# A change to a kernel

A Trainium2 kernel in Tile for eight cores. Each change is traced through the code before it is run; then its result is given, and at the end why.

## The inputs

From the reference program:

~~~python
kernel_name = 'mk_seq_postln_d1_jaxref_r8_d86d16'
_drawn_inputs = setup_float32
def setup_float32(seed: int=0):
    np.random.seed(seed)
    _w = jnp.asarray
    def _L0_attn_setup():
        import jax, jax.numpy as jnp
        import numpy as np
        B, S, D_IN, D_H = (8, 512, 128, 128)
        def _uniform(k, shape, bound):
            return jax.random.uniform(k, shape, jnp.float32, -bound, bound)
        def log_g(v):
            return jnp.where(v >= 0, jnp.log(jnp.where(v >= 0, v + 0.5, 1.0)), -jax.nn.softplus(-v))
        key = jax.random.key(0)
        ks = jax.random.split(key, 5)
        stdv = 1.0 / np.sqrt(D_IN)
        x = jax.random.normal(ks[0], (B, S, D_IN), jnp.float32)
        Wz = _uniform(ks[1], (D_H, D_IN), stdv)
        bz = _uniform(ks[2], (D_H,), stdv)
        Wh = _uniform(ks[3], (D_H, D_IN), stdv)
        bh = _uniform(ks[4], (D_H,), stdv)
        return {'x': x, 'Wz': Wz, 'bz': bz, 'Wh': Wh, 'bh': bh}
    _L0_attn_in = _L0_attn_setup()
    def _L0_ffn_setup():
        import jax, jax.numpy as jnp
        import numpy as np
        B, T, E, C, H, G = (2, 256, 8, 128, 256, 16)
        key = jax.random.key(0)
        ks = jax.random.split(key, 7)
        return {'hidden_states': jax.random.normal(ks[0], (B, T, C), jnp.float32), 'w_red': jax.random.normal(ks[1], (C, G), jnp.float32) * 0.02, 'wg': jax.random.normal(ks[2], (E, G), jnp.float32), 'W1': jax.random.normal(ks[3], (E, C, H), jnp.float32) * 0.02, 'b1': jax.random.normal(ks[4], (E, H), jnp.float32) * 0.02, 'W2': jax.random.normal(ks[5], (E, H, C), jnp.float32) * 0.02, 'b2': jax.random.normal(ks[6], (E, C), jnp.float32) * 0.02}
    _L0_ffn_in = _L0_ffn_setup()
    _d = {'L0_attn_x': _L0_attn_in['x'], 'L0_attn_Wz': _L0_attn_in['Wz'], 'L0_attn_bz': _L0_attn_in['bz'], 'L0_attn_Wh': _L0_attn_in['Wh'], 'L0_attn_bh': _L0_attn_in['bh'], 'L0_ffn_w_red': _L0_ffn_in['w_red'], 'L0_ffn_wg': _L0_ffn_in['wg'], 'L0_ffn_W1': _L0_ffn_in['W1'], 'L0_ffn_b1': _L0_ffn_in['b1'], 'L0_ffn_W2': _L0_ffn_in['W2'], 'L0_ffn_b2': _L0_ffn_in['b2']}
    _x0 = _d['L0_attn_x']
    _d['L0_attn_x'] = jax.random.normal(jax.random.fold_in(jax.random.key(0), 1), (8, 512, 128), dtype=_x0.dtype)
    del _x0
    return _d
def setup_float32(seed=0):
    import zlib
    import numpy as np
    out = dict(_drawn_inputs(seed))
    spreads = {}
    factors = {'L0_attn_bz': 8.0,
     'L0_ffn_w_red': 8.0,
     'L0_ffn_wg': 8.0,
     'L0_ffn_W1': 8.0,
     'L0_ffn_b1': 8.0,
     'L0_ffn_W2': 8.0,
     'L0_ffn_b2': 8.0}
    for name, (base, spread) in spreads.items():
        noise = np.random.default_rng([zlib.crc32(name.encode()), seed]).standard_normal(out[name].shape)
        drawn = base * np.exp(spread * noise) if base else spread * noise
        out[name] = jnp.asarray(drawn.astype(out[name].dtype))
    for name, factor in factors.items():
        out[name] = (out[name] * factor).astype(out[name].dtype)
    return out
def setup_inputs():
    return {k: jnp.asarray(v).astype(jnp.bfloat16) for k, v in setup_float32(0).items()}
~~~

## The kernel

This version passes the check below.

~~~python
from concourse import mybir
F32 = mybir.dt.float32
BF16 = mybir.dt.bfloat16
U32 = mybir.dt.uint32
ALU = mybir.AluOpType
ACTF = mybir.ActivationFunctionType
AX = mybir.AxisListType
EPS = 1e-5
BIG = 1e30
def input_shard_spec():
    return {"L0_attn_x": (("core_a", "core_b", "hbm"), None, None)}
def kernel(tc, ins, outs):
    nc = tc.nc
    x = ins["L0_attn_x"]
    Wz, bz, Wh, bh = (ins["L0_attn_" + k] for k in ("Wz", "bz", "Wh", "bh"))
    w_red, wg, W1, b1, W2, b2 = (
        ins["L0_ffn_" + k] for k in ("w_red", "wg", "W1", "b1", "W2", "b2")
    )
    out = outs[0]
    with tc.sbuf_pool(name="sb", bufs=1) as sb, tc.psum_pool(name="ps", bufs=1) as ps:
        xin = sb.tile([128, 2, 2, 128], BF16, name="xin")
        xr = x[0, :, :].rearrange("(h p j) c -> h p j c", h=2, j=2)
        wzh = sb.tile([128, 2, 128], BF16, name="wzh")
        bias = sb.tile([128, 2], BF16, name="bias")
        wred = sb.tile([128, 16], BF16, name="wred")
        wgs = sb.tile([8, 16], BF16, name="wgs")
        w1 = sb.tile([128, 8, 128, 2], BF16, name="w1")
        w2 = sb.tile([128, 8, 2, 128], BF16, name="w2")
        b1s = sb.tile([8, 256], BF16, name="b1s")
        b2s = sb.tile([8, 128], BF16, name="b2s")
        nc.sync.dma_start(out=xin[:, 0], in_=xr[0])
        nc.scalar.dma_start(out=wzh[:, 0], in_=Wz[:, :])
        nc.scalar.dma_start(out=wzh[:, 1], in_=Wh[:, :])
        nc.sync.dma_start(out=xin[:, 1], in_=xr[1])
        nc.gpsimd.dma_start(out=bias[:, 0:1], in_=bz[:].rearrange("(p o) -> p o", o=1))
        nc.gpsimd.dma_start(out=bias[:, 1:2], in_=bh[:].rearrange("(p o) -> p o", o=1))
        nc.sync.dma_start(out=wgs[:], in_=wg[:, :])
        nc.sync.dma_start(out=wred[:], in_=w_red[:, :])
        nc.sync.dma_start(
            out=w1[:].rearrange("c e q k -> c e (q k)"), in_=W1[:, :, :].rearrange("e c h -> c e h")
        )
        nc.sync.dma_start(
            out=w2[:].rearrange("q e k c -> q e (k c)"),
            in_=W2[:, :, :].rearrange("e (q k) c -> q e (k c)", k=2),
        )
        nc.gpsimd.dma_start(out=b1s[:], in_=b1[:, :])
        nc.gpsimd.dma_start(out=b2s[:], in_=b2[:, :])
        ident = sb.tile([128, 128], BF16, name="ident")
        nc.vector.memset(ident[:], 1.0)
        nc.gpsimd.affine_select(
            out=ident[:], in_=ident[:], compare_op=ALU.is_equal, fill=0.0, base=0,
            pattern=[[-1, 128]], channel_multiplier=1,
        )
        identf = sb.tile([8, 8], F32, name="identf")
        nc.vector.tensor_copy(identf[:], ident[0:8, 0:8])
        iota8 = sb.tile([128, 8], F32, name="iota8")
        nc.gpsimd.iota(iota8[:], pattern=[[1, 8]], base=0, channel_multiplier=0,
                       allow_small_or_imprecise_dtypes=True)
        cb = sb.tile([128, 152], BF16, name="cb")
        nc.vector.tensor_scalar(cb[:, 0:128], ident[:], -1.0 / 128, None, ALU.add)
        cf = sb.tile([128, 136], F32, name="cf")
        nc.vector.tensor_scalar(cf[:, 0:128], cb[:, 0:128], 0.25, None, ALU.mult)
        mhalf = sb.tile([128, 2], F32, name="mhalf")
        nc.vector.memset(mhalf[:], -0.5)
        onehot = sb.tile([128, 4, 128], BF16, name="onehot")
        nc.gpsimd.memset(onehot[:], 0.0)
        b1a = sb.tile([128, 4, 128, 2], BF16, name="b1a")
        nc.gpsimd.memset(b1a[:], 0.0)
        b2a = sb.tile([128, 2, 128], BF16, name="b2a")
        nc.gpsimd.memset(b2a[:], 0.0)
        bsc = sb.tile([128, 3], F32, name="bsc")
        nc.vector.tensor_scalar(bsc[:, 0:2], bias[:], 0.5, None, ALU.mult)
        nc.vector.tensor_scalar(bsc[:, 2:3], bias[:, 1:2], 2.0, None, ALU.mult)
        pw = ps.tile([128, 2, 128], BF16, name="pw", tag="m", bufs=2)
        nc.tensor.transpose(pw[:, 0], wzh[:, 0], ident[:])
        nc.tensor.transpose(pw[:, 1], wzh[:, 1], ident[:])
        wT = sb.tile([128, 2, 128], BF16, name="wT")
        nc.vector.tensor_copy(wT[:, 0], pw[:, 0])
        nc.vector.tensor_scalar(wT[:, 1], pw[:, 1], 2.0, None, ALU.mult)
        xT = sb.tile([128, 2, 128, 2], BF16, name="xT")
        H = sb.tile([128, 2, 128, 2], F32, name="H")
        def front(h):
            px = ps.tile([128, 2, 128], BF16, name=f"px{h}", tag="m", bufs=2)
            for j in range(2):
                nc.tensor.transpose(px[:, j], xin[:, h, j], ident[:])
            nc.vector.tensor_copy(xT[:, h], px[:].rearrange("d j p -> d p j"))
            kp = ps.tile([128, 2, 256], F32, name=f"kp{h}", tag="m", bufs=2)
            rhs = xT[:, h].rearrange("d p j -> d (p j)")
            nc.tensor.matmul(kp[:, 0], lhsT=wT[:, 0], rhs=rhs, start=True, stop=True)
            nc.tensor.matmul(kp[:, 1], lhsT=wT[:, 1], rhs=rhs, start=True, stop=True)
            t = sb.tile([128, 256], F32, name=f"t{h}")
            t2 = sb.tile([128, 256], F32, name=f"t2{h}")
            u = sb.tile([128, 256], F32, name=f"u{h}")
            a = sb.tile([128, 256], F32, name=f"a{h}")
            tp = sb.tile([128, 256], F32, name=f"tp{h}")
            b = sb.tile([128, 256], F32, name=f"b{h}")
            nc.scalar.activation(t2[:], kp[:, 1], ACTF.Tanh, bias=bsc[:, 1:2], scale=0.25)
            nc.scalar.activation(t[:], kp[:, 0], ACTF.Tanh, bias=bsc[:, 0:1], scale=0.5)
            nc.vector.scalar_tensor_tensor(u[:], kp[:, 1], bsc[:, 2:3], t2[:], ALU.add, ALU.max)
            nc.vector.tensor_scalar(a[:], t[:], -0.5, 0.5, ALU.mult, ALU.add)
            nc.vector.tensor_scalar(tp[:], t[:], 1.0, None, ALU.add)
            nc.vector.scalar_tensor_tensor(b[:], u[:], 1.0, tp[:], ALU.add, ALU.mult)
            init = 2.0 if h == 0 else H[:, 0, 127, 1:2]
            nc.vector.tensor_tensor_scan(
                H[:, h].rearrange("d p j -> d (p j)"), a[:], b[:], init, ALU.mult, ALU.add
            )
        def router_weights():
            sq = sb.tile([8, 16], F32, name="wgsq")
            ssq = sb.tile([8, 1], F32, name="wgssq")
            nc.vector.tensor_tensor(sq[:], wgs[:], wgs[:], ALU.mult)
            nc.vector.tensor_reduce(ssq[:], sq[:], AX.X, ALU.add)
            nc.vector.tensor_scalar(ssq[:], ssq[:], 1e-8, None, ALU.max)
            inv = sb.tile([8, 1], F32, name="wginv")
            nc.gpsimd.tensor_tensor(inv[:], ssq[:], mhalf[0:8, 0:1], ALU.pow)
            wgn = sb.tile([8, 16], F32, name="wgn")
            nc.vector.tensor_scalar(wgn[:], wgs[:], inv[:, 0:1], None, ALU.mult)
            pg = ps.tile([16, 8], F32, name="pg", tag="m", bufs=2)
            nc.tensor.transpose(pg[:], wgn[:], identf[:])
            wgT = sb.tile([16, 8], F32, name="wgT")
            nc.vector.tensor_copy(wgT[:], pg[:])
            pr = ps.tile([16, 128], F32, name="pr", tag="m", bufs=2)
            nc.tensor.matmul(pr[:], lhsT=wred[:], rhs=cb[:, 0:128], start=True, stop=True)
            wrT = sb.tile([16, 128], F32, name="wrT")
            nc.vector.tensor_copy(wrT[:], pr[:])
            pwr = ps.tile([128, 8], F32, name="pwr", tag="m", bufs=2)
            nc.tensor.matmul(pwr[:], lhsT=wrT[:], rhs=wgT[:], start=True, stop=True)
            nc.vector.tensor_scalar(cf[:, 128:136], pwr[:], 0.25, None, ALU.mult)
            r1 = sb.tile([128, 8], F32, name="r1")
            r2 = sb.tile([128, 8], F32, name="r2")
            nc.vector.tensor_copy(cb[:, 128:136], pwr[:])
            nc.vector.tensor_tensor(r1[:], pwr[:], cb[:, 128:136], ALU.subtract)
            nc.vector.tensor_copy(cb[:, 136:144], r1[:])
            nc.vector.tensor_tensor(r2[:], r1[:], cb[:, 136:144], ALU.subtract)
            nc.vector.tensor_copy(cb[:, 144:152], r2[:])
        def expert_bias():
            mp = sb.tile([8, 4], F32, name="mp")
            nb = sb.tile([8, 4], F32, name="nb")
            ms = sb.tile([8, 2], F32, name="ms")
            nc.vector.tensor_tensor(mp[:], ident[0:8, 0:4], ident[0:8, 4:8], ALU.add)
            nc.vector.tensor_scalar(nb[:], mp[:], -1.0, BIG, ALU.add, ALU.mult)
            nc.vector.tensor_reduce(ms[:], identf[:].rearrange("e (s p) -> e s p", s=2), AX.X, ALU.add)
            for p in range(4):
                nc.vector.tensor_scalar(
                    b1a[0:8, p].rearrange("e q k -> e (q k)"), b1s[:],
                    mp[:, p : p + 1], nb[:, p : p + 1], ALU.mult, ALU.add,
                )
            for s in range(2):
                nc.vector.tensor_scalar(b2a[0:8, s], b2s[:], ms[:, s : s + 1], None, ALU.mult)
        every = [sb.tile([128, 8, 256], BF16, name=f"every{h}") for h in range(2)]
        ots = []
        def back(h):
            psy = ps.tile([128, 2, 136], F32, name=f"psy{h}", tag="m", bufs=2)
            ssq = sb.tile([128, 2], F32, name=f"ssq{h}")
            junk = sb.tile([128, 2, 128], F32, name=f"junk{h}")
            rstd = sb.tile([128, 2], F32, name=f"rstd{h}")
            mx = sb.tile([128, 2, 8], F32, name=f"mx{h}")
            ix = sb.tile([128, 2, 8], U32, name=f"ix{h}")
            m = sb.tile([128, 2, 2], F32, name=f"msk{h}")
            D = sb.tile([128, 2, 2, 128], BF16, name=f"D{h}")
            x1 = sb.tile([128, 2, 128], BF16, name=f"x1{h}")
            for j in range(2):
                y = psy[:, j]
                nc.tensor.matmul(y, lhsT=H[:, h, :, j], rhs=cf[:], start=True, stop=False)
                xl = xT[:, h, :, j]
                nc.tensor.matmul(y, lhsT=xl, rhs=cb[:, 0:136], start=False, stop=False)
                nc.tensor.matmul(psy[:, j, 128:136], lhsT=xl, rhs=cb[:, 136:144], start=False, stop=False)
                nc.tensor.matmul(psy[:, j, 128:136], lhsT=xl, rhs=cb[:, 144:152], start=False, stop=True)
            for j in range(2):
                nc.scalar.activation(
                    junk[:, j], psy[:, j, 0:128], ACTF.Square, scale=128.0 ** -0.5,
                    accum_out=ssq[:, j : j + 1],
                )
            nc.vector.tensor_scalar(rstd[:], ssq[:], EPS, None, ALU.add)
            nc.gpsimd.tensor_tensor(rstd[:], rstd[:], mhalf[:], ALU.pow)
            for j in range(2):
                lg = psy[:, j, 128:136]
                nc.vector.max(mx[:, j], lg)
                nc.vector.max_index(ix[:, j], mx[:, j], lg)
                nc.vector.tensor_scalar(m[:, j, 0:1], ix[:, j, 0:1], 4.0, None, ALU.is_lt)
                nc.vector.tensor_scalar(m[:, j, 1:2], ix[:, j, 0:1], 4.0, None, ALU.is_ge)
                nc.vector.tensor_scalar(onehot[:, 2 * h + j, 0:8], iota8[:], ix[:, j, 0:1], None, ALU.is_equal)
                for s in range(2):
                    nc.vector.tensor_scalar(D[:, j, s], ident[:], m[:, j, s : s + 1], None, ALU.mult)
            for j in range(2):
                nc.vector.tensor_scalar(x1[:, j], psy[:, j, 0:128], rstd[:, j : j + 1], None, ALU.mult)
            nh = sb.tile([128, 2], F32, name=f"nh{h}")
            bi = sb.tile([128, 2], F32, name=f"bi{h}")
            th = sb.tile([128, 2, 8], F32, name=f"th{h}")
            sr = sb.tile([128, 2], F32, name=f"sr{h}")
            w = sb.tile([128, 2, 2], F32, name=f"w{h}")
            nc.vector.tensor_scalar(nh[:], rstd[:], -0.5, None, ALU.mult)
            nc.vector.scalar_tensor_tensor(bi[:], mx[:, :, 0], -1.0, nh[:], ALU.mult, ALU.mult)
            for j in range(2):
                nc.scalar.activation(th[:, j], psy[:, j, 128:136], ACTF.Tanh,
                                     bias=bi[:, j : j + 1], scale=nh[:, j : j + 1])
            nc.vector.tensor_scalar(th[:], th[:], 1.0, None, ALU.add)
            nc.vector.reciprocal(th[:], th[:])
            nc.vector.tensor_reduce(sr[:], th[:], AX.X, ALU.add)
            nc.vector.tensor_scalar(sr[:], sr[:], 2.0, -8.0, ALU.mult, ALU.add)
            nc.vector.reciprocal(sr[:], sr[:])
            for j in range(2):
                nc.vector.tensor_scalar(w[:, j], m[:, j], sr[:, j : j + 1], None, ALU.mult)
            psx = ps.tile([128, 2, 2, 128], F32, name=f"psx{h}", tag="m", bufs=2)
            pso = ps.tile([128, 2, 128], F32, name=f"pso{h}", tag="m", bufs=2)
            xm = sb.tile([128, 2, 256], BF16, name=f"xm{h}")
            oh = sb.tile([128, 256], BF16, name=f"oh{h}")
            for j in range(2):
                nc.tensor.matmul(pso[:, j], lhsT=onehot[:, 2 * h + j], rhs=ident[:], start=True, stop=True)
            nc.scalar.copy(oh[:], pso[:].rearrange("e j t -> e (j t)"))
            for j in range(2):
                nc.tensor.matmul(psx[:, j], lhsT=x1[:, j], rhs=D[:, j].rearrange("t s u -> t (s u)"),
                                 start=True, stop=True)
            nc.vector.tensor_copy(xm[:, 0].rearrange("c (j t) -> c j t", j=2), psx[:, :, 0])
            nc.scalar.copy(xm[:, 1].rearrange("c (j t) -> c j t", j=2), psx[:, :, 1])
            gh = sb.tile([128, 8, 256], BF16, name=f"gh{h}")
            for q in range(2):
                p1 = ps.tile([128, 4, 256], F32, name=f"p1{h}{q}", tag="p1", bufs=2)
                for i in range(4):
                    p, k = 2 * q + i // 2, i % 2
                    nc.tensor.matmul(p1[:, i], lhsT=b1a[:, p, :, k], rhs=oh[:], start=True, stop=False)
                    nc.tensor.matmul(p1[:, i], lhsT=w1[:, p, :, k], rhs=xm[:, 0], start=False, stop=False)
                    nc.tensor.matmul(p1[:, i], lhsT=w1[:, 4 + p, :, k], rhs=xm[:, 1], start=False, stop=True)
                nc.scalar.activation(
                    gh[:, 4 * q : 4 * q + 4].rearrange("a i t -> a (i t)"),
                    p1[:].rearrange("a i t -> a (i t)"), ACTF.Gelu,
                )
            z = sb.tile([128, 2, 128], F32, name=f"z{h}")
            mv = sb.tile([128, 2, 2], F32, name=f"mv{h}")
            st = sb.tile([128, 2, 6], F32, name=f"st{h}")
            r2 = sb.tile([128, 2], F32, name=f"rs2{h}")
            ot = sb.tile([128, 256], BF16, name=f"ot{h}")
            for j in range(2):
                p2 = ps.tile([128, 2, 128], F32, name=f"p2{h}{j}", tag="p2", bufs=2)
                js = slice(j * 128, (j + 1) * 128)
                nc.tensor.matmul(p2[:], lhsT=oh[:, js], rhs=b2a[:], start=True, stop=False)
                for i in range(8):
                    p, k = i // 2, i % 2
                    nc.tensor.matmul(p2[:], lhsT=gh[:, i, js], rhs=w2[:, p::4, k, :],
                                     start=False, stop=(i == 7))
                nc.vector.scalar_tensor_tensor(z[:, j], p2[:, 0], w[:, j, 0:1], x1[:, j], ALU.mult, ALU.add)
                nc.vector.scalar_tensor_tensor(z[:, j], p2[:, 1], w[:, j, 1:2], z[:, j], ALU.mult, ALU.add)
                nc.vector.bn_stats(st[:, j], z[:, j])
                nc.vector.bn_aggr(mv[:, j], st[:, j])
            nc.vector.tensor_scalar(r2[:], mv[:, :, 1], EPS, None, ALU.add)
            nc.gpsimd.tensor_tensor(r2[:], r2[:], mhalf[:], ALU.pow)
            for j in range(2):
                nc.vector.tensor_scalar(ot[:, j * 128 : (j + 1) * 128], z[:, j], mv[:, j, 0:1],
                                        r2[:, j : j + 1], ALU.subtract, ALU.mult)
            ots.append(ot)
        front(0)
        router_weights()
        front(1)
        expert_bias()
        outr = out[:, :, :].rearrange("r (h p j) c -> h p r (j c)", h=2, j=2)
        with tc.collective(
            replica_groups=[list(range(8))], shared_outs=[every[0][:], every[1][:]], sems=2
        ) as cc:
            for h in range(2):
                back(h)
                cc.remote_dma_broadcast_einops(
                    every[h][:], ots[h][:], remote_sem=cc.sems[h], repeat="R p f -> S p R f"
                )
                cc.wait_inc(cc.sems[h], 16, acquire=[every[h][:]])
                nc.sync.dma_start(out=outr[h], in_=every[h][:])
~~~

## The check

Each version is built for the chip and then run in the instruction-level simulator with its race detector on. The run must end, and the outputs must be finite and agree with the reference within bounds. A version can fail by a data race, a semaphore race, a deadlock, NaN or inf, wrong values, a read of memory that it has not written, or a refusal by the build. The simulator fills memory that was never written with NaN and refuses most reads of bytes that still belong to an earlier tile. Tile gives a tile its slot at its first write; tiles of one tag take their slots in the order in which the code first writes them, while other ready work may be reordered; a deadlock over slots is found when the kernel is built. The race detector takes semaphore waits and drains, with what follows from them, as order. Queue order serves between TensorE's matmuls and transposes, except in the row-tile case below; on another engine it does not order a compute instruction's write after an earlier compute instruction's read, whatever the distance. It also counts as data races, when nothing orders them, two engines on one PSUM bank and 32-partition quadrant, reads included; two matmuls from different row tiles of one tiling mode into one bank and quadrant; and two Pool instructions in which different Q7 cores both read or both write the same 16 partitions, the cores being counted from each operand's start partition. A wait on an engine's compute instruction covers its earlier compute instructions. Most reads of SBUF or PSUM bytes last written under another tensor's name are refused, padding included.

## Change 1, to the kernel above

~~~diff
--- before.py
+++ after.py
@@ -11,13 +11,20 @@
     return {"L0_attn_x": (("core_a", "core_b", "hbm"), None, None)}
 def kernel(tc, ins, outs):
     nc = tc.nc
+    V, A, G, P = nc.vector, nc.scalar, nc.gpsimd, nc.tensor
     x = ins["L0_attn_x"]
     Wz, bz, Wh, bh = (ins["L0_attn_" + k] for k in ("Wz", "bz", "Wh", "bh"))
     w_red, wg, W1, b1, W2, b2 = (
         ins["L0_ffn_" + k] for k in ("w_red", "wg", "W1", "b1", "W2", "b2")
     )
     out = outs[0]
-    with tc.sbuf_pool(name="sb", bufs=1) as sb, tc.psum_pool(name="ps", bufs=1) as ps:
+    with (
+        tc.sbuf_pool(name="sb", bufs=1) as sb,
+        tc.psum_pool(name="ps", bufs=1) as ps,
+        tc.manual_schedule(),
+    ):
+        def bank(tag, shape, dt, name):
+            return ps.tile(shape, dt, name=name, tag=tag, bufs=1)
         xin = sb.tile([128, 2, 2, 128], BF16, name="xin")
         xr = x[0, :, :].rearrange("(h p j) c -> h p j c", h=2, j=2)
         wzh = sb.tile([128, 2, 128], BF16, name="wzh")
@@ -29,236 +36,288 @@
         b1s = sb.tile([8, 256], BF16, name="b1s")
         b2s = sb.tile([8, 128], BF16, name="b2s")
         nc.sync.dma_start(out=xin[:, 0], in_=xr[0])
-        nc.scalar.dma_start(out=wzh[:, 0], in_=Wz[:, :])
-        nc.scalar.dma_start(out=wzh[:, 1], in_=Wh[:, :])
+        A.dma_start(out=bias[:, 0:1], in_=bz[:].rearrange("(p o) -> p o", o=1))
+        nc.sync.dma_start(out=wzh[:, 1], in_=Wh[:, :])
+        nc.sync.dma_start(out=wzh[:, 0], in_=Wz[:, :])
+        A.dma_start(out=bias[:, 1:2], in_=bh[:].rearrange("(p o) -> p o", o=1))
         nc.sync.dma_start(out=xin[:, 1], in_=xr[1])
-        nc.gpsimd.dma_start(out=bias[:, 0:1], in_=bz[:].rearrange("(p o) -> p o", o=1))
-        nc.gpsimd.dma_start(out=bias[:, 1:2], in_=bh[:].rearrange("(p o) -> p o", o=1))
         nc.sync.dma_start(out=wgs[:], in_=wg[:, :])
         nc.sync.dma_start(out=wred[:], in_=w_red[:, :])
+        nc.sync.dma_start(out=b1s[:], in_=b1[:, :])
         nc.sync.dma_start(
             out=w1[:].rearrange("c e q k -> c e (q k)"), in_=W1[:, :, :].rearrange("e c h -> c e h")
         )
+        nc.sync.dma_start(out=b2s[:], in_=b2[:, :])
         nc.sync.dma_start(
             out=w2[:].rearrange("q e k c -> q e (k c)"),
             in_=W2[:, :, :].rearrange("e (q k) c -> q e (k c)", k=2),
         )
-        nc.gpsimd.dma_start(out=b1s[:], in_=b1[:, :])
-        nc.gpsimd.dma_start(out=b2s[:], in_=b2[:, :])
         ident = sb.tile([128, 128], BF16, name="ident")
-        nc.vector.memset(ident[:], 1.0)
-        nc.gpsimd.affine_select(
+        G.memset(ident[:], 1.0)
+        G.affine_select(
             out=ident[:], in_=ident[:], compare_op=ALU.is_equal, fill=0.0, base=0,
             pattern=[[-1, 128]], channel_multiplier=1,
         )
+        iota8 = sb.tile([128, 8], F32, name="iota8")
+        G.iota(iota8[:], pattern=[[1, 8]], base=0, channel_multiplier=0,
+               allow_small_or_imprecise_dtypes=True)
         identf = sb.tile([8, 8], F32, name="identf")
-        nc.vector.tensor_copy(identf[:], ident[0:8, 0:8])
-        iota8 = sb.tile([128, 8], F32, name="iota8")
-        nc.gpsimd.iota(iota8[:], pattern=[[1, 8]], base=0, channel_multiplier=0,
-                       allow_small_or_imprecise_dtypes=True)
+        G.tensor_copy(identf[:], ident[0:8, 0:8])
+        b1a = sb.tile([128, 4, 128, 2], BF16, name="b1a")
+        b2a = sb.tile([128, 2, 128], BF16, name="b2a")
+        onehot = sb.tile([128, 4, 128], BF16, name="onehot")
+        warm = sb.tile([128, 1], F32, name="warm")
+        V.memset(warm[:], 0.0)
+        A.activation(warm[:], warm[:], ACTF.Sigmoid)
+        V.memset(onehot[:], 0.0)
+        V.memset(b1a[:], 0.0)
+        V.memset(b2a[:], 0.0)
         cb = sb.tile([128, 152], BF16, name="cb")
-        nc.vector.tensor_scalar(cb[:, 0:128], ident[:], -1.0 / 128, None, ALU.add)
+        V.tensor_scalar(cb[:, 0:128], ident[:], -1.0 / 128, None, ALU.add)
         cf = sb.tile([128, 136], F32, name="cf")
-        nc.vector.tensor_scalar(cf[:, 0:128], cb[:, 0:128], 0.25, None, ALU.mult)
-        mhalf = sb.tile([128, 2], F32, name="mhalf")
-        nc.vector.memset(mhalf[:], -0.5)
-        onehot = sb.tile([128, 4, 128], BF16, name="onehot")
-        nc.gpsimd.memset(onehot[:], 0.0)
-        b1a = sb.tile([128, 4, 128, 2], BF16, name="b1a")
-        nc.gpsimd.memset(b1a[:], 0.0)
-        b2a = sb.tile([128, 2, 128], BF16, name="b2a")
-        nc.gpsimd.memset(b2a[:], 0.0)
-        bsc = sb.tile([128, 3], F32, name="bsc")
-        nc.vector.tensor_scalar(bsc[:, 0:2], bias[:], 0.5, None, ALU.mult)
-        nc.vector.tensor_scalar(bsc[:, 2:3], bias[:, 1:2], 2.0, None, ALU.mult)
-        pw = ps.tile([128, 2, 128], BF16, name="pw", tag="m", bufs=2)
-        nc.tensor.transpose(pw[:, 0], wzh[:, 0], ident[:])
-        nc.tensor.transpose(pw[:, 1], wzh[:, 1], ident[:])
-        wT = sb.tile([128, 2, 128], BF16, name="wT")
-        nc.vector.tensor_copy(wT[:, 0], pw[:, 0])
-        nc.vector.tensor_scalar(wT[:, 1], pw[:, 1], 2.0, None, ALU.mult)
+        V.tensor_copy(cf[:, 0:128], cb[:, 0:128])
         xT = sb.tile([128, 2, 128, 2], BF16, name="xT")
         H = sb.tile([128, 2, 128, 2], F32, name="H")
-        def front(h):
-            px = ps.tile([128, 2, 128], BF16, name=f"px{h}", tag="m", bufs=2)
-            for j in range(2):
-                nc.tensor.transpose(px[:, j], xin[:, h, j], ident[:])
-            nc.vector.tensor_copy(xT[:, h], px[:].rearrange("d j p -> d p j"))
-            kp = ps.tile([128, 2, 256], F32, name=f"kp{h}", tag="m", bufs=2)
+        bsc = sb.tile([128, 4], F32, name="bsc")
+        wT = sb.tile([128, 2, 128], BF16, name="wT")
+        kps = [None, None]
+        def xpose(h):
+            px = bank(f"b{h}", [128, 2, 128], BF16, f"px{h}")
+            for j in range(2):
+                P.transpose(px[:, j], xin[:, h, j], ident[:])
+            V.tensor_copy(xT[:, h], px[:].rearrange("d j p -> d p j"))
+        def proj(h):
+            kp = bank(f"p1{h}", [128, 4, 256], F32, f"kp{h}")
+            kps[h] = kp
             rhs = xT[:, h].rearrange("d p j -> d (p j)")
-            nc.tensor.matmul(kp[:, 0], lhsT=wT[:, 0], rhs=rhs, start=True, stop=True)
-            nc.tensor.matmul(kp[:, 1], lhsT=wT[:, 1], rhs=rhs, start=True, stop=True)
-            t = sb.tile([128, 256], F32, name=f"t{h}")
-            t2 = sb.tile([128, 256], F32, name=f"t2{h}")
-            u = sb.tile([128, 256], F32, name=f"u{h}")
-            a = sb.tile([128, 256], F32, name=f"a{h}")
-            tp = sb.tile([128, 256], F32, name=f"tp{h}")
-            b = sb.tile([128, 256], F32, name=f"b{h}")
-            nc.scalar.activation(t2[:], kp[:, 1], ACTF.Tanh, bias=bsc[:, 1:2], scale=0.25)
-            nc.scalar.activation(t[:], kp[:, 0], ACTF.Tanh, bias=bsc[:, 0:1], scale=0.5)
-            nc.vector.scalar_tensor_tensor(u[:], kp[:, 1], bsc[:, 2:3], t2[:], ALU.add, ALU.max)
-            nc.vector.tensor_scalar(a[:], t[:], -0.5, 0.5, ALU.mult, ALU.add)
-            nc.vector.tensor_scalar(tp[:], t[:], 1.0, None, ALU.add)
-            nc.vector.scalar_tensor_tensor(b[:], u[:], 1.0, tp[:], ALU.add, ALU.mult)
-            init = 2.0 if h == 0 else H[:, 0, 127, 1:2]
-            nc.vector.tensor_tensor_scan(
+            P.matmul(kp[:, 2], lhsT=wT[:, 1], rhs=rhs, start=True, stop=True)
+            P.matmul(kp[:, 0], lhsT=wT[:, 0], rhs=rhs, start=True, stop=True)
+        gate = {}
+        def gates(h):
+            kp = kps[h]
+            sg = sb.tile([128, 256], F32, name=f"sg{h}")
+            z = sb.tile([128, 256], F32, name=f"zz{h}")
+            a = sb.tile([128, 256], F32, name=f"aa{h}")
+            g = sb.tile([128, 256], F32, name=f"gg{h}")
+            b = sb.tile([128, 256], F32, name=f"bb{h}")
+            A.activation(sg[:], kp[:, 2], ACTF.Sigmoid, bias=bsc[:, 1:2])
+            A.activation(z[:], kp[:, 0], ACTF.Sigmoid, bias=bsc[:, 0:1])
+            A.activation(a[:], kp[:, 0], ACTF.Sigmoid, bias=bsc[:, 2:3], scale=-1.0)
+            V.scalar_tensor_tensor(g[:], kp[:, 2], bsc[:, 3:4], sg[:], ALU.add, ALU.max)
+            V.tensor_tensor(b[:], g[:], z[:], ALU.mult)
+            gate[h] = (a, b)
+        def scan(h):
+            a, b = gate[h]
+            init = 0.5 if h == 0 else H[:, 0, 127, 1:2]
+            V.tensor_tensor_scan(
                 H[:, h].rearrange("d p j -> d (p j)"), a[:], b[:], init, ALU.mult, ALU.add
             )
-        def router_weights():
+        wgT = sb.tile([16, 8], F32, name="wgT")
+        wrT = sb.tile([16, 128], F32, name="wrT")
+        pr_ = {}
+        def router_weights_a():
             sq = sb.tile([8, 16], F32, name="wgsq")
             ssq = sb.tile([8, 1], F32, name="wgssq")
-            nc.vector.tensor_tensor(sq[:], wgs[:], wgs[:], ALU.mult)
-            nc.vector.tensor_reduce(ssq[:], sq[:], AX.X, ALU.add)
-            nc.vector.tensor_scalar(ssq[:], ssq[:], 1e-8, None, ALU.max)
-            inv = sb.tile([8, 1], F32, name="wginv")
-            nc.gpsimd.tensor_tensor(inv[:], ssq[:], mhalf[0:8, 0:1], ALU.pow)
             wgn = sb.tile([8, 16], F32, name="wgn")
-            nc.vector.tensor_scalar(wgn[:], wgs[:], inv[:, 0:1], None, ALU.mult)
-            pg = ps.tile([16, 8], F32, name="pg", tag="m", bufs=2)
-            nc.tensor.transpose(pg[:], wgn[:], identf[:])
-            wgT = sb.tile([16, 8], F32, name="wgT")
-            nc.vector.tensor_copy(wgT[:], pg[:])
-            pr = ps.tile([16, 128], F32, name="pr", tag="m", bufs=2)
-            nc.tensor.matmul(pr[:], lhsT=wred[:], rhs=cb[:, 0:128], start=True, stop=True)
-            wrT = sb.tile([16, 128], F32, name="wrT")
-            nc.vector.tensor_copy(wrT[:], pr[:])
-            pwr = ps.tile([128, 8], F32, name="pwr", tag="m", bufs=2)
-            nc.tensor.matmul(pwr[:], lhsT=wrT[:], rhs=wgT[:], start=True, stop=True)
-            nc.vector.tensor_scalar(cf[:, 128:136], pwr[:], 0.25, None, ALU.mult)
+            G.tensor_tensor(sq[:], wgs[:], wgs[:], ALU.mult)
+            V.tensor_reduce(ssq[:], sq[:], AX.X, ALU.add)
+            G.tensor_scalar(ssq[:], ssq[:], 1e-8, -0.5, ALU.max, ALU.pow)
+            G.tensor_scalar(wgn[:], wgs[:], ssq[:, 0:1], None, ALU.mult)
+            pg = bank("b3", [16, 8], F32, "pg")
+            P.transpose(pg[:], wgn[:], identf[:])
+            V.tensor_copy(wgT[:], pg[:])
+            pr = bank("b2", [16, 128], F32, "pr")
+            P.matmul(pr[:], lhsT=wred[:], rhs=cb[:, 0:128], start=True, stop=True)
+            V.tensor_copy(wrT[:], pr[:])
+        def router_weights_b():
+            pwr = bank("b3", [128, 8], F32, "pwr")
+            P.matmul(pwr[:], lhsT=wrT[:], rhs=wgT[:], start=True, stop=True)
+            w = cf[:, 128:136]
+            V.tensor_copy(w, pwr[:])
             r1 = sb.tile([128, 8], F32, name="r1")
             r2 = sb.tile([128, 8], F32, name="r2")
-            nc.vector.tensor_copy(cb[:, 128:136], pwr[:])
-            nc.vector.tensor_tensor(r1[:], pwr[:], cb[:, 128:136], ALU.subtract)
-            nc.vector.tensor_copy(cb[:, 136:144], r1[:])
-            nc.vector.tensor_tensor(r2[:], r1[:], cb[:, 136:144], ALU.subtract)
-            nc.vector.tensor_copy(cb[:, 144:152], r2[:])
+            V.tensor_copy(cb[:, 128:136], w)
+            V.tensor_tensor(r1[:], w, cb[:, 128:136], ALU.subtract)
+            V.tensor_copy(cb[:, 136:144], r1[:])
+            V.tensor_tensor(r2[:], r1[:], cb[:, 136:144], ALU.subtract)
+            V.tensor_copy(cb[:, 144:152], r2[:])
         def expert_bias():
             mp = sb.tile([8, 4], F32, name="mp")
             nb = sb.tile([8, 4], F32, name="nb")
             ms = sb.tile([8, 2], F32, name="ms")
-            nc.vector.tensor_tensor(mp[:], ident[0:8, 0:4], ident[0:8, 4:8], ALU.add)
-            nc.vector.tensor_scalar(nb[:], mp[:], -1.0, BIG, ALU.add, ALU.mult)
-            nc.vector.tensor_reduce(ms[:], identf[:].rearrange("e (s p) -> e s p", s=2), AX.X, ALU.add)
+            G.tensor_tensor(mp[:], identf[:, 0:4], identf[:, 4:8], ALU.add)
+            G.tensor_scalar(nb[:], mp[:], -1.0, BIG, ALU.add, ALU.mult)
+            V.tensor_reduce(ms[:], identf[:].rearrange("e (s p) -> e s p", s=2), AX.X, ALU.add)
             for p in range(4):
-                nc.vector.tensor_scalar(
+                G.tensor_scalar(
                     b1a[0:8, p].rearrange("e q k -> e (q k)"), b1s[:],
                     mp[:, p : p + 1], nb[:, p : p + 1], ALU.mult, ALU.add,
                 )
             for s in range(2):
-                nc.vector.tensor_scalar(b2a[0:8, s], b2s[:], ms[:, s : s + 1], None, ALU.mult)
+                G.tensor_scalar(b2a[0:8, s], b2s[:], ms[:, s : s + 1], None, ALU.mult)
         every = [sb.tile([128, 8, 256], BF16, name=f"every{h}") for h in range(2)]
-        ots = []
-        def back(h):
-            psy = ps.tile([128, 2, 136], F32, name=f"psy{h}", tag="m", bufs=2)
-            ssq = sb.tile([128, 2], F32, name=f"ssq{h}")
-            junk = sb.tile([128, 2, 128], F32, name=f"junk{h}")
-            rstd = sb.tile([128, 2], F32, name=f"rstd{h}")
-            mx = sb.tile([128, 2, 8], F32, name=f"mx{h}")
-            ix = sb.tile([128, 2, 8], U32, name=f"ix{h}")
-            m = sb.tile([128, 2, 2], F32, name=f"msk{h}")
-            D = sb.tile([128, 2, 2, 128], BF16, name=f"D{h}")
-            x1 = sb.tile([128, 2, 128], BF16, name=f"x1{h}")
-            for j in range(2):
-                y = psy[:, j]
-                nc.tensor.matmul(y, lhsT=H[:, h, :, j], rhs=cf[:], start=True, stop=False)
+        ots = [sb.tile([128, 256], BF16, name=f"ot{h}") for h in range(2)]
+        S = [{}, {}]
+        def T(h, name, shape, dt=F32):
+            t = sb.tile(shape, dt, name=f"{name}_{h}")
+            S[h][name] = t
+            return t
+        def ymm(h):
+            psy = bank(f"b{h}", [128, 2, 136], F32, f"psy{h}")
+            S[h]["psy"] = psy
+            for j in range(2):
                 xl = xT[:, h, :, j]
-                nc.tensor.matmul(y, lhsT=xl, rhs=cb[:, 0:136], start=False, stop=False)
-                nc.tensor.matmul(psy[:, j, 128:136], lhsT=xl, rhs=cb[:, 136:144], start=False, stop=False)
-                nc.tensor.matmul(psy[:, j, 128:136], lhsT=xl, rhs=cb[:, 144:152], start=False, stop=True)
-            for j in range(2):
-                nc.scalar.activation(
-                    junk[:, j], psy[:, j, 0:128], ACTF.Square, scale=128.0 ** -0.5,
-                    accum_out=ssq[:, j : j + 1],
-                )
-            nc.vector.tensor_scalar(rstd[:], ssq[:], EPS, None, ALU.add)
-            nc.gpsimd.tensor_tensor(rstd[:], rstd[:], mhalf[:], ALU.pow)
+                P.matmul(psy[:, j], lhsT=xl, rhs=cb[:, 0:136], start=True, stop=False)
+                P.matmul(psy[:, j, 128:136], lhsT=xl, rhs=cb[:, 136:144], start=False, stop=False)
+                P.matmul(psy[:, j, 128:136], lhsT=xl, rhs=cb[:, 144:152], start=False, stop=False)
+                P.matmul(psy[:, j], lhsT=H[:, h, :, j], rhs=cf[:], start=False, stop=True)
+        def squares(h):
+            psy = S[h]["psy"]
+            ssq = T(h, "ssq", [128, 2])
+            junk = T(h, "junk", [128, 2, 128])
+            rstd = T(h, "rstd", [128, 2])
+            for j in range(2):
+                A.activation(junk[:, j], psy[:, j, 0:128], ACTF.Square, scale=128.0 ** -0.5,
+                             accum_out=ssq[:, j : j + 1])
+            G.tensor_scalar(rstd[:], ssq[:], EPS, -0.5, ALU.add, ALU.pow)
+        def argmax(h):
+            psy = S[h]["psy"]
+            mx = T(h, "mx", [128, 2, 8])
+            ix = T(h, "ix", [128, 2, 8], U32)
+            m = T(h, "m", [128, 2, 2], BF16)
+            D = T(h, "D", [128, 2, 2, 128], BF16)
             for j in range(2):
                 lg = psy[:, j, 128:136]
-                nc.vector.max(mx[:, j], lg)
-                nc.vector.max_index(ix[:, j], mx[:, j], lg)
-                nc.vector.tensor_scalar(m[:, j, 0:1], ix[:, j, 0:1], 4.0, None, ALU.is_lt)
-                nc.vector.tensor_scalar(m[:, j, 1:2], ix[:, j, 0:1], 4.0, None, ALU.is_ge)
-                nc.vector.tensor_scalar(onehot[:, 2 * h + j, 0:8], iota8[:], ix[:, j, 0:1], None, ALU.is_equal)
-                for s in range(2):
-                    nc.vector.tensor_scalar(D[:, j, s], ident[:], m[:, j, s : s + 1], None, ALU.mult)
-            for j in range(2):
-                nc.vector.tensor_scalar(x1[:, j], psy[:, j, 0:128], rstd[:, j : j + 1], None, ALU.mult)
-            nh = sb.tile([128, 2], F32, name=f"nh{h}")
-            bi = sb.tile([128, 2], F32, name=f"bi{h}")
-            th = sb.tile([128, 2, 8], F32, name=f"th{h}")
-            sr = sb.tile([128, 2], F32, name=f"sr{h}")
-            w = sb.tile([128, 2, 2], F32, name=f"w{h}")
-            nc.vector.tensor_scalar(nh[:], rstd[:], -0.5, None, ALU.mult)
-            nc.vector.scalar_tensor_tensor(bi[:], mx[:, :, 0], -1.0, nh[:], ALU.mult, ALU.mult)
-            for j in range(2):
-                nc.scalar.activation(th[:, j], psy[:, j, 128:136], ACTF.Tanh,
-                                     bias=bi[:, j : j + 1], scale=nh[:, j : j + 1])
-            nc.vector.tensor_scalar(th[:], th[:], 1.0, None, ALU.add)
-            nc.vector.reciprocal(th[:], th[:])
-            nc.vector.tensor_reduce(sr[:], th[:], AX.X, ALU.add)
-            nc.vector.tensor_scalar(sr[:], sr[:], 2.0, -8.0, ALU.mult, ALU.add)
-            nc.vector.reciprocal(sr[:], sr[:])
-            for j in range(2):
-                nc.vector.tensor_scalar(w[:, j], m[:, j], sr[:, j : j + 1], None, ALU.mult)
-            psx = ps.tile([128, 2, 2, 128], F32, name=f"psx{h}", tag="m", bufs=2)
-            pso = ps.tile([128, 2, 128], F32, name=f"pso{h}", tag="m", bufs=2)
-            xm = sb.tile([128, 2, 256], BF16, name=f"xm{h}")
-            oh = sb.tile([128, 256], BF16, name=f"oh{h}")
-            for j in range(2):
-                nc.tensor.matmul(pso[:, j], lhsT=onehot[:, 2 * h + j], rhs=ident[:], start=True, stop=True)
-            nc.scalar.copy(oh[:], pso[:].rearrange("e j t -> e (j t)"))
-            for j in range(2):
-                nc.tensor.matmul(psx[:, j], lhsT=x1[:, j], rhs=D[:, j].rearrange("t s u -> t (s u)"),
-                                 start=True, stop=True)
-            nc.vector.tensor_copy(xm[:, 0].rearrange("c (j t) -> c j t", j=2), psx[:, :, 0])
-            nc.scalar.copy(xm[:, 1].rearrange("c (j t) -> c j t", j=2), psx[:, :, 1])
-            gh = sb.tile([128, 8, 256], BF16, name=f"gh{h}")
-            for q in range(2):
-                p1 = ps.tile([128, 4, 256], F32, name=f"p1{h}{q}", tag="p1", bufs=2)
-                for i in range(4):
-                    p, k = 2 * q + i // 2, i % 2
-                    nc.tensor.matmul(p1[:, i], lhsT=b1a[:, p, :, k], rhs=oh[:], start=True, stop=False)
-                    nc.tensor.matmul(p1[:, i], lhsT=w1[:, p, :, k], rhs=xm[:, 0], start=False, stop=False)
-                    nc.tensor.matmul(p1[:, i], lhsT=w1[:, 4 + p, :, k], rhs=xm[:, 1], start=False, stop=True)
-                nc.scalar.activation(
-                    gh[:, 4 * q : 4 * q + 4].rearrange("a i t -> a (i t)"),
-                    p1[:].rearrange("a i t -> a (i t)"), ACTF.Gelu,
-                )
-            z = sb.tile([128, 2, 128], F32, name=f"z{h}")
-            mv = sb.tile([128, 2, 2], F32, name=f"mv{h}")
-            st = sb.tile([128, 2, 6], F32, name=f"st{h}")
-            r2 = sb.tile([128, 2], F32, name=f"rs2{h}")
-            ot = sb.tile([128, 256], BF16, name=f"ot{h}")
-            for j in range(2):
-                p2 = ps.tile([128, 2, 128], F32, name=f"p2{h}{j}", tag="p2", bufs=2)
-                js = slice(j * 128, (j + 1) * 128)
-                nc.tensor.matmul(p2[:], lhsT=oh[:, js], rhs=b2a[:], start=True, stop=False)
-                for i in range(8):
-                    p, k = i // 2, i % 2
-                    nc.tensor.matmul(p2[:], lhsT=gh[:, i, js], rhs=w2[:, p::4, k, :],
-                                     start=False, stop=(i == 7))
-                nc.vector.scalar_tensor_tensor(z[:, j], p2[:, 0], w[:, j, 0:1], x1[:, j], ALU.mult, ALU.add)
-                nc.vector.scalar_tensor_tensor(z[:, j], p2[:, 1], w[:, j, 1:2], z[:, j], ALU.mult, ALU.add)
-                nc.vector.bn_stats(st[:, j], z[:, j])
-                nc.vector.bn_aggr(mv[:, j], st[:, j])
-            nc.vector.tensor_scalar(r2[:], mv[:, :, 1], EPS, None, ALU.add)
-            nc.gpsimd.tensor_tensor(r2[:], r2[:], mhalf[:], ALU.pow)
-            for j in range(2):
-                nc.vector.tensor_scalar(ot[:, j * 128 : (j + 1) * 128], z[:, j], mv[:, j, 0:1],
-                                        r2[:, j : j + 1], ALU.subtract, ALU.mult)
-            ots.append(ot)
-        front(0)
-        router_weights()
-        front(1)
+                V.max(mx[:, j], lg)
+                V.max_index(ix[:, j], mx[:, j], lg)
+            V.tensor_scalar(m[:, :, 0], ix[:, :, 0], 4.0, None, ALU.is_lt)
+            V.tensor_scalar(m[:, :, 1], ix[:, :, 0], 4.0, None, ALU.is_ge)
+            V.tensor_tensor(
+                D[:], ident[:, None, None, :].to_broadcast([128, 2, 2, 128]),
+                m[:, :, :, None].to_broadcast([128, 2, 2, 128]), ALU.mult)
+            for j in range(2):
+                V.tensor_scalar(onehot[:, 2 * h + j, 0:8], iota8[:], ix[:, j, 0:1], None, ALU.is_equal)
+        def ohT(h):
+            pso = bank(f"b{2+h}", [128, 2, 128], F32, f"pso{h}")
+            oh = T(h, "oh", [128, 256], BF16)
+            for j in range(2):
+                P.matmul(pso[:, j], lhsT=onehot[:, 2 * h + j], rhs=ident[:], start=True, stop=True)
+            A.copy(oh[:], pso[:].rearrange("e j t -> e (j t)"))
+        def x1xm(h):
+            psy, rstd, D = S[h]["psy"], S[h]["rstd"], S[h]["D"]
+            x1 = T(h, "x1", [128, 2, 128], BF16)
+            V.tensor_scalar(x1[:, 0], psy[:, 0, 0:128], rstd[:, 0:1], None, ALU.mult)
+            V.tensor_scalar(x1[:, 1], psy[:, 1, 0:128], rstd[:, 1:2], None, ALU.mult)
+            psx = bank(f"b{2+h}", [128, 2, 2, 128], F32, f"psx{h}")
+            xm = T(h, "xm", [128, 2, 256], BF16)
+            for j in range(2):
+                P.matmul(psx[:, j], lhsT=x1[:, j], rhs=D[:, j].rearrange("t s u -> t (s u)"),
+                         start=True, stop=True)
+            V.tensor_copy(xm[:, 0].rearrange("c (j t) -> c j t", j=2), psx[:, :, 0])
+            A.copy(xm[:, 1].rearrange("c (j t) -> c j t", j=2), psx[:, :, 1])
+        def score(h):
+            psy, rstd, mx, m = (S[h][k] for k in ("psy", "rstd", "mx", "m"))
+            nh = T(h, "nh", [128, 2])
+            bi = T(h, "bi", [128, 2])
+            th = T(h, "th", [128, 2, 8])
+            sr = T(h, "sr", [128, 2])
+            w = T(h, "w", [128, 2, 2])
+            V.tensor_scalar(nh[:], rstd[:], -0.5, None, ALU.mult)
+            V.scalar_tensor_tensor(bi[:], mx[:, :, 0], -1.0, nh[:], ALU.mult, ALU.mult)
+            for j in range(2):
+                A.activation(th[:, j], psy[:, j, 128:136], ACTF.Tanh,
+                             bias=bi[:, j : j + 1], scale=nh[:, j : j + 1])
+            V.tensor_scalar(th[:], th[:], 1.0, None, ALU.add)
+            V.reciprocal(th[:], th[:])
+            V.tensor_reduce(sr[:], th[:], AX.X, ALU.add)
+            V.tensor_scalar(sr[:], sr[:], 2.0, -8.0, ALU.mult, ALU.add)
+            V.reciprocal(sr[:], sr[:])
+            for j in range(2):
+                V.tensor_scalar(w[:, j], m[:, j], sr[:, j : j + 1], None, ALU.mult)
+        def l1(h, q):
+            oh, xm = S[h]["oh"], S[h]["xm"]
+            gh = S[h].get("gh") or T(h, "gh", [128, 8, 256], BF16)
+            p1 = bank(f"p1{q}", [128, 4, 256], F32, f"p1_{h}{q}")
+            for i in range(4):
+                p, k = 2 * q + i // 2, i % 2
+                P.matmul(p1[:, i], lhsT=b1a[:, p, :, k], rhs=oh[:], start=True, stop=False)
+                P.matmul(p1[:, i], lhsT=w1[:, p, :, k], rhs=xm[:, 0], start=False, stop=False)
+                P.matmul(p1[:, i], lhsT=w1[:, 4 + p, :, k], rhs=xm[:, 1], start=False, stop=True)
+            A.activation(
+                gh[:, 4 * q : 4 * q + 4].rearrange("a i t -> a (i t)"),
+                p1[:].rearrange("a i t -> a (i t)"), ACTF.Gelu,
+            )
+        def l2(h, j):
+            oh, gh, w, x1 = (S[h][k] for k in ("oh", "gh", "w", "x1"))
+            if j == 0:
+                T(h, "z", [128, 2, 128])
+                T(h, "mv", [128, 2, 2])
+                T(h, "st", [128, 2, 6])
+                T(h, "r2", [128, 2])
+            z, mv, st, r2 = (S[h][k] for k in ("z", "mv", "st", "r2"))
+            p2 = bank(f"b{h + 2 * j}", [128, 2, 128], F32, f"p2_{h}{j}")
+            js = slice(j * 128, (j + 1) * 128)
+            P.matmul(p2[:], lhsT=oh[:, js], rhs=b2a[:], start=True, stop=False)
+            for i in range(8):
+                p, k = i // 2, i % 2
+                P.matmul(p2[:], lhsT=gh[:, i, js], rhs=w2[:, p::4, k, :], start=False, stop=(i == 7))
+            V.scalar_tensor_tensor(z[:, j], p2[:, 0], w[:, j, 0:1], x1[:, j], ALU.mult, ALU.add)
+            V.scalar_tensor_tensor(z[:, j], p2[:, 1], w[:, j, 1:2], z[:, j], ALU.mult, ALU.add)
+            V.bn_stats(st[:, j], z[:, j])
+            V.bn_aggr(mv[:, j], st[:, j])
+            G.tensor_scalar(r2[:, j : j + 1], mv[:, j, 1:2], EPS, -0.5, ALU.add, ALU.pow)
+            V.tensor_scalar(ots[h][:, js], z[:, j], mv[:, j, 0:1], r2[:, j : j + 1],
+                            ALU.subtract, ALU.mult)
+        xpose(0)
+        pw = bank("b2", [128, 128], BF16, "pw0")
+        P.transpose(pw[:], wzh[:, 1], ident[:])
+        V.tensor_copy(wT[:, 1], pw[:])
+        pw = bank("b3", [128, 128], BF16, "pw1")
+        P.transpose(pw[:], wzh[:, 0], ident[:])
+        A.copy(wT[:, 0], pw[:])
+        V.tensor_copy(bsc[:, 0:2], bias[:])
+        proj(0)
+        V.tensor_scalar(bsc[:, 2:3], bias[:, 0:1], -1.0, None, ALU.mult)
+        V.tensor_scalar(bsc[:, 3:4], bias[:, 1:2], 0.5, None, ALU.add)
+        xpose(1)
+        proj(1)
+        gates(0)
+        router_weights_a()
+        scan(0)
+        router_weights_b()
+        gates(1)
+        ymm(0)
+        squares(0)
         expert_bias()
+        argmax(0)
+        ohT(0)
+        scan(1)
+        x1xm(0)
+        ymm(1)
         outr = out[:, :, :].rearrange("r (h p j) c -> h p r (j c)", h=2, j=2)
         with tc.collective(
             replica_groups=[list(range(8))], shared_outs=[every[0][:], every[1][:]], sems=2
         ) as cc:
-            for h in range(2):
-                back(h)
+            def send(h):
                 cc.remote_dma_broadcast_einops(
                     every[h][:], ots[h][:], remote_sem=cc.sems[h], repeat="R p f -> S p R f"
                 )
                 cc.wait_inc(cc.sems[h], 16, acquire=[every[h][:]])
-                nc.sync.dma_start(out=outr[h], in_=every[h][:])
+            squares(1)
+            l1(0, 0)
+            l1(0, 1)
+            argmax(1)
+            ohT(1)
+            x1xm(1)
+            score(0)
+            l2(0, 0)
+            l2(0, 1)
+            score(1)
+            send(0)
+            l1(1, 0)
+            l1(1, 1)
+            nc.sync.dma_start(out=outr[0], in_=every[0][:])
+            l2(1, 0)
+            l2(1, 1)
+            send(1)
+            nc.sync.dma_start(out=outr[1], in_=every[1][:])
~~~

### Trace

1. The hunks, in order.
 - Engine aliases, `tc.manual_schedule()`, and `bank(tag, ...)` with `bufs=1`: tags b0 to b3, p10, p11 replace m, p1, p2.
 - Loads: `bias` moves to the Activation queue, `wzh`, `b1s`, `b2s` to SP.
 - Constants: `ident` and `identf` on Pool; memsets on Vector; `warm` added; `mhalf` gone; `cf` loses its factor 0.25; `bsc` has four columns.
 - `front` becomes `xpose`, `proj`, `gates`, `scan`, with Sigmoid in place of Tanh.
 - Router weights are split in two; `expert_bias` moves to Pool, except its reduction into `ms`.
 - `back` becomes `ymm`, `squares`, `argmax`, `ohT`, `x1xm`, `score`, `l1`, `l2`, with tiles kept in `S[h]`; `m` is BF16 and `D` one broadcast product.
 - The two halves are interleaved; `send(h)` holds the broadcast and `wait_inc`.

2. PSUM space. `kp` and `p1` are 4*256*4 = 4096 bytes, two banks each under p10 and p11, so four banks. On b0 to b3 the largest tile is `psx`, 2*2*128*4 = 2048 bytes, one bank; `psy` is 1088. Four plus four is eight banks, exactly the eight that the Trainium skill's PSUM page gives. It fits.

3. Can a one-slot tag wait on a reader that comes later in the code?
 - b0: `px0`, `psy0`, `p2_00`. The last read of `psy0` is the Tanh in `score(0)`, and `score(0)` stands before `l2(0, 0)`.
 - b1: `px1`, `psy1`, `p2_10`. `score(1)` stands before `send(0)`, well before `l2(1, 0)`.
 - b2: `pw0`, `pr`, `pso0`, `psx0`, `p2_01` (h + 2j = 2). Each is read out before the next of the tag is written.
 - b3: `pw1`, `pg`, `pwr`, `pso1`, `psx1`, `p2_11`. The same holds; `pg` is copied to `wgT` before `pwr` is written in `router_weights_b`.
 - p10: `kp0`, `p1_00`, `p1_10`; `gates(0)` precedes `l1(0, 0)`, whose Gelu precedes `l1(1, 0)`.
 - p11: `kp1`, `p1_01`, `p1_11`; `gates(1)` precedes `l1(0, 1)`.
 Every dependency points backwards in program order, so fixed per-engine order makes no cycle.

4. Is the gate arithmetic still the same? Before, `b` was (u+1)(t+1) = 2g*2z = 4gz, with init 2.0 and `cf` times 0.25. Now `b = g*z`, init 0.5, and `cf` is a plain copy. `a` is sigmoid(-kz - bz), from `scale=-1.0` and `bsc[:, 2:3]` = -bz, so 1 - z. `g` is max(kh + bh + 0.5, sigmoid(kh + bh)), from `bsc[:, 3:4]`; for v >= 0 the linear branch is larger, for v < 0 the sigmoid. `wT[:, 1]` is Wh transposed and no longer doubled, and `kp[:, 2]` uses it. The scales agree.

5. Does every `bsc` column exist before use? `V.tensor_copy(bsc[:, 0:2], bias[:])` and both tensor_scalars precede `gates(0)`, and the tracked dependencies carry over to ScalarE. Yes. `kp[:, 1]` and `kp[:, 3]` are never written, but no line reads them either.

6. Bank pairs in `kp`: index 0 starts at byte 0 and index 2 at 2048, so they lie in separate banks. ScalarE may read `kp[:, 0]` for `z` and `a` while VectorE reads `kp[:, 2]` for `g`. The one shared bank, `kp[:, 2]`, is read by the `sg` activation and then by `g`, which takes `sg` as input. No collision.

7. Accumulation in `ymm`. For j=0 `start=True` covers all 136 columns; the two corrections add on 128:136; the H matmul covers 136 and adds everywhere. For j=1 `start=True` clears the bank's bits, as the Trainium skill says of `first_mm`, but only bits are cleared and the j=0 group has ended. The sum x*(I-1/128) + H*(I-1/128) plus logits is whole. In `cf`, 127/128 and -1/128 are exact after the BF16 copy, and `cf[:, 128:136]` holds the F32 weights from `pwr` unscaled.

8. The weight split: `cb[:, 128:136]` is rounded from `w`, `r1 = w - cb`, then two more parts. It now reads the F32 copy in SBUF instead of `pwr`, with the same value. All of `cb` and `cf` is written in `router_weights_b`, before `ymm(0)`.

9. Pool legality. All the new Pool operands are SBUF, among them `wgs`, `ssq`, `identf`, `b1s`, `b1a[0:8]`, `b2a[0:8]`, `mv`. None is PSUM. All start at partition 0, so each core keeps its own partitions and the Q7 overlap rule is not met. `pow` was run on Pool as tensor_tensor; it is now the second op of tensor_scalar. The Trainium skill does not say which ALU ops that form takes; nothing printed forbids it, and the values, max(ssq, 1e-8)^-0.5 and (v + EPS)^-0.5, are finite.

10. `expert_bias`: mp is 1 on the expert's own p, `nb` is (mp - 1)*1e30, finite in BF16. The Vector memsets of `b1a` and `b2a` are written first, Pool overwrites rows 0:8, and the overlap orders them. `l1(0, 0)` comes later.

11. `argmax`: `ix[:, :, 0]` against 4.0 gives `m` as 0 or 1, exact in BF16. For `D`, `ident` repeats over (j, s) and `m[:, :, :, None]` over 128 columns, both [128,2,2,128], so D[t,j,s,u] = ident[t,u]*m[t,j,s] as before. Three free dimensions fit the three-pattern form. `w` multiplies BF16 `m` by F32 `sr` into F32. `onehot[:, 2 * h + j, 0:8]` touches disjoint slices for the two halves.

12. Shared banks between engines: `squares` on ScalarE and `argmax` on VectorE both read `psy`, and the two `xm` copies both read `psx`. The dependency tracking serializes same-bank pairs of two engines within a tensor, so these are ordered. A question is whether `manual_schedule` drops that tracking; the kernel has no hand-written semaphores for its compute, and only order is named by the call. No printed line shows a drop.

13. `S[h].get("gh") or T(...)`: q=0 finds None and creates; q=1 finds the tile object and keeps it unless the object is false. No printed line gives it a false value. Would all tiles made in `T` share a slot through the variable `t`? Each passes an explicit `name`, `gh_0`, `x1_0` and so on. The rule puts the variable's name as the default, so the given name should stand in for it. If the slot were shared, `x1` would block. This stays a small doubt. The names are unique: `z_0` against `zz0`, `r2_0` against `r2`.

14. The collective. `ots[0]` is finished in `l2(0, 1)` before `send(0)`; `sems[0]` gets one wait of 16 and `sems[1]` another, as before. `every[0]` is read by SP after the wait with `acquire`. Every core sends half 0 before waiting for it, whichever engine holds the wait, and half 1's sending needs only half 0's arrivals. No cross-core cycle. `l2(1, ...)` writes `ots[1]`, not the bytes in flight.

15. Weighing. No certain fault was found. The riskiest new access is the first write of `p2_00` over `psy0` on b0, closed by `score(0)` standing before `l2(0, 0)`. Remaining doubts are Pool's tensor_scalar with `pow` and how `T`'s tiles get tags. The forecast is a pass.

Verdict before the run: it passes the check (chance of passing: 80 in 100).

### Result

The version was refused by the build.

~~~text
AssertionError: tensor_scalar on nc.gpsimd: op0=max and op1=pow must each be one of bypass, add, subtract, mult, max, min, is_equal, is_gt, is_ge, is_le, is_lt, the Pool engine's TENSOR_SCALAR op set (neuron-cc: NCC_IXCG966 "Instruction engine check failed (Pool)"; a bit-vector op pair is a Vector-engine-only form there, NCC_IBIR766). not_equal and the bit-vector ops run on nc.vector.tensor_scalar; divide, pow, mod and abs_max on neither engine's tensor_scalar
~~~

## Trying a fix

The message refuses `tensor_scalar` on `nc.gpsimd` with op0=max and op1=pow. That pair is `G.tensor_scalar(ssq[:], ssq[:], 1e-8, -0.5, ALU.max, ALU.pow)` in `router_weights_a`. The passing kernel did the max on VectorE and the power as a Pool `tensor_tensor` against `mhalf`; the change fused the two and dropped `mhalf`. Step 9 of the trace noticed this form and left it a doubt. The same slip stands in `squares` and in `l2`, each with `ALU.add, ALU.pow`. The message excludes `pow` from VectorE's `tensor_scalar` as well, so another engine alias is no cure. A repair can keep max or add as a single-op `tensor_scalar` and supply an exponent tensor of -0.5 for Pool's `tensor_tensor`, the form that already passed.

~~~diff
--- before.py
+++ after.py
@@ -69,4 +69,6 @@
         warm = sb.tile([128, 1], F32, name="warm")
         V.memset(warm[:], 0.0)
+        mhalf = sb.tile([128, 2], F32, name="mhalf")
+        V.memset(mhalf[:], -0.5)
         A.activation(warm[:], warm[:], ACTF.Sigmoid)
         V.memset(onehot[:], 0.0)
@@ -122,5 +124,6 @@
             G.tensor_tensor(sq[:], wgs[:], wgs[:], ALU.mult)
             V.tensor_reduce(ssq[:], sq[:], AX.X, ALU.add)
-            G.tensor_scalar(ssq[:], ssq[:], 1e-8, -0.5, ALU.max, ALU.pow)
+            G.tensor_scalar(ssq[:], ssq[:], 1e-8, None, ALU.max)
+            G.tensor_tensor(ssq[:], ssq[:], mhalf[0:8, 0:1], ALU.pow)
             G.tensor_scalar(wgn[:], wgs[:], ssq[:, 0:1], None, ALU.mult)
             pg = bank("b3", [16, 8], F32, "pg")
@@ -180,5 +183,6 @@
                 A.activation(junk[:, j], psy[:, j, 0:128], ACTF.Square, scale=128.0 ** -0.5,
                              accum_out=ssq[:, j : j + 1])
-            G.tensor_scalar(rstd[:], ssq[:], EPS, -0.5, ALU.add, ALU.pow)
+            G.tensor_scalar(rstd[:], ssq[:], EPS, None, ALU.add)
+            G.tensor_tensor(rstd[:], rstd[:], mhalf[:], ALU.pow)
         def argmax(h):
             psy = S[h]["psy"]
@@ -266,5 +270,6 @@
             V.bn_stats(st[:, j], z[:, j])
             V.bn_aggr(mv[:, j], st[:, j])
-            G.tensor_scalar(r2[:, j : j + 1], mv[:, j, 1:2], EPS, -0.5, ALU.add, ALU.pow)
+            G.tensor_scalar(r2[:, j : j + 1], mv[:, j, 1:2], EPS, None, ALU.add)
+            G.tensor_tensor(r2[:, j : j + 1], r2[:, j : j + 1], mhalf[:, j : j + 1], ALU.pow)
             V.tensor_scalar(ots[h][:, js], z[:, j], mv[:, j, 0:1], r2[:, j : j + 1],
                             ALU.subtract, ALU.mult)
~~~

All three `pow` uses become Pool `tensor_tensor`, and the remaining Pool `tensor_scalar` ops are max, add and mult, all in the printed set. `mhalf` costs 8 bytes per partition and is written before its readers. Every Pool operand starts at partition 0, so each core keeps its own partitions, and Tile orders the in-place pairs. The build stopped at the first pair, so a later fault may have been hidden, most likely in the broadcast views of `D`; that risk is moderate. Chance of passing: 81 in 100.

The patched version passed the check.

The pass confirms that the message's fault is gone and that no second one lay behind it for the check; the patched version was not run on a chip. No run tested the three splits apart. The patch cures the fault and gives up the fused form: each of the three places issues one more Pool instruction, and `mhalf` returns. Its data are 8 bytes per partition, but its slot is padded to 32. The add or the maximum could also stand on `nc.vector`, as before the change.

## Why change 1 failed

The rule that decides comes from the message: on `nc.gpsimd`, both ops of a `tensor_scalar` must belong to Pool's own op set for that instruction, whatever its `tensor_tensor` accepts. Before the change, the lines were protected by keeping the power in a separate Pool `tensor_tensor`, with the exponent read from a constant tile. `router_weights_a()` is called before `squares(0)` and `l2(0, 0)`, so its line is refused first.

On a chip. The build refuses this version, so no program exists and nothing reaches a chip.

The trace in hindsight. Step 9 went wrong. It reached the exact spot, writing that `pow` "is now the second op of tensor_scalar", and then closed on "nothing printed forbids it", that is, on the absence of a rule. It assumed that an op proved on tensor_tensor carries over to tensor_scalar on the same engine.

The printed code gave a sign, though not the rule itself: the passing kernel already has the two-op form, as in `nc.vector.tensor_scalar(sr[:], sr[:], 2.0, -8.0, ALU.mult, ALU.add)`, yet for all three powers it keeps a constant tile and a separate Pool tensor_tensor. The step also treated the three lines as one doubt, and step 15 ranked the doubt below the reuse of b0.

Step 8 ended on a false sentence: `router_weights_b` writes only columns 128 to 151 of `cb` and 128 to 135 of `cf`. Columns 0 to 127 of both are written among the constants. Its conclusion, that all of it is written before `ymm(0)`, holds.

Step 12 left a question about order open on the ground that no line shows a drop. The patched version keeps `tc.manual_schedule()` and passes, so that worry did not come true.

Step 14 reached a right conclusion on a false ground when it said that half 1's sending needs half 0's arrivals. As written here, without `block_collective=True`, `cc.wait_inc` only declares the coming count and holds no engine. This core's later accesses of `every[0]`, here the DMA to `outr[0]`, wait for it; the sending of half 1 touches `ots[1]` and `every[1]`, so it does not.

To carry over. When a change puts an op into a tensor_scalar on Pool, whether fused from a tensor_tensor or moved from another engine, check the op against that instruction's own op set: `pow`, accepted in Pool's tensor_tensor, is refused in the tensor_scalar of Pool and of VectorE alike.
